# A change to a kernel

A Trainium2 kernel in raw Bass. Each change is traced through the code before it is run; then its result is given, and at the end why.

## The inputs

From the reference program:

~~~python
kernel_name = 'mk_xattn_ffn_d2_seqx_r8_5e05f7'
~~~

The reference program's inputs, by name, type and shape:

~~~text
x: float32 [128, 64, 128]
ctx_1024: float32 [128, 64, 128]
mask_BxS2_bf0: bool [128, 64]
L0_xattn_Wq: float32 [128, 128]
L0_xattn_bq: float32 [128]
L0_xattn_Wk: float32 [128, 128]
L0_xattn_bk: float32 [128]
L0_xattn_Wv: float32 [128, 128]
L0_xattn_bv: float32 [128]
L0_xattn_Wo: float32 [128, 128]
L0_xattn_bo: float32 [128]
L0_ffn_norm_scale: float32 [128]
L0_ffn_gate_w: float32 [32, 128]
L0_ffn_gate_b: float32 [32]
L0_ffn_w1: float32 [32, 256, 128]
L0_ffn_b1: float32 [32, 256]
L0_ffn_w2: float32 [32, 128, 128]
L0_ffn_b2: float32 [32, 128]
L1_xattn_Wq: float32 [128, 128]
L1_xattn_bq: float32 [128]
L1_xattn_Wk: float32 [128, 128]
L1_xattn_bk: float32 [128]
L1_xattn_Wv: float32 [128, 128]
L1_xattn_bv: float32 [128]
L1_xattn_Wo: float32 [128, 128]
L1_xattn_bo: float32 [128]
L1_ffn_gate_w: float32 [8, 128]
L1_ffn_w1: float32 [8, 352, 128]
L1_ffn_w3: float32 [8, 352, 128]
L1_ffn_w2: float32 [8, 128, 352]
~~~

## The kernel

This version passes the check below. Parts that the changes do not touch are left out, as marked.

~~~python
from contextlib import ExitStack
from functools import partial
import concourse.bass as bass
from concourse import mybir
F32 = mybir.dt.float32
BF16 = mybir.dt.bfloat16
F16 = mybir.dt.float16
I32 = mybir.dt.int32
U32 = mybir.dt.uint32
U8 = mybir.dt.uint8
ALU = mybir.AluOpType
ACT = mybir.ActivationFunctionType
AX = mybir.AxisListType
P = 128
B, S, D = 128, 64, 128
HEADS = 16
HD = D // HEADS
TOKENS = B * S
TILES = TOKENS // P
ITERS = TILES // 2
UNITS = 4
# ... lines 22 to 24 left out
E0, K0, F0 = 32, 4, 128
# ... lines 26 to 28 left out
SLOT_TILES = [TOKENS * K0 // P + E0, TOKENS * K1 // P + 2 * E1]
# ... lines 30 to 36 left out
class Step:
    def __init__(self, m, c, base=0):
        self.m, self.c, self.base = m, c, base
        self.n = m * 2 + c
        self.half = m + c // 2
        self.par = c % 2
        self.g = self.n + base
    def at(self, k):
        return Step(self.m, self.c + k, self.base)
    def first(self, k):
        return isinstance(self.g, int) and self.g < k
class Quad(Step):
    def __init__(self, m4, c, base=0):
# ... lines 50 to 53 left out
    def at(self, k):
        return Quad(self.m4, self.c + k, self.base)
class Oct(Step):
    def __init__(self, m8, c, base=0):
# ... lines 58 to 62 left out
    def at(self, k):
        return Oct(self.m8, self.c + k, self.base)
def hold(eng, sem, value):
    eng.wait_ge(sem, value)
    eng.nop(nofuse=True)
def build(nc, a, out, ts, ys, bias_parts):
    with ExitStack() as ctx:
        def sb(name, shape, dt=F32):
            return ctx.enter_context(nc.sbuf_tensor(name, shape, dt))
        def sem(name):
            return ctx.enter_context(nc.semaphore(name))
        bank = [ctx.enter_context(nc.psum_tensor(f"bank{i}", [P, 512], F32)) for i in range(8)]
        X = sb("X", [P, TILES, D])
# ... lines 76 to 84 left out
        ident = sb("ident", [P, P])
        head_of = sb("head_of", [P, 4])
        before = sb("before", [P, P], BF16)
        ones_b = sb("ones_b", [P, P], BF16)
# ... lines 89 to 98 left out
        bo3 = [sb(f"bo3_{q}", [P, D], BF16) for q in range(2)]
# ... lines 100 to 107 left out
        def carve(width, dt=F32):
            lo = place[0]
            place[0] += width if dt in (F32, I32, U32) else (width + 1) // 2
            assert place[0] <= ARENA, place[0]
            v = arena[:, lo:place[0]]
            return v if dt == F32 else v.bitcast(dt)
# ... lines 114 to 116 left out
        def carve2(width, dt=F32):
            return [carve(width, dt) for _ in range(2)]
# ... lines 119 to 139 left out
        with nc.Block() as block:
# ... lines 141 to 178 left out
            def _(dve):
# ... lines 180 to 198 left out
                nc.vector.tensor_scalar(mask_rows[:].rearrange("b i s -> b (i s)"), mask_u8, MASKED, None,
                                        ALU.mult).then_inc(setup_dve, 1)
                dve.wait_ge(bv_wo, 1)
                nc.vector.tensor_tensor(bo_f.rearrange("p (l d) -> p l d", l=2),
                                        bank[0][:, 0:2 * D].rearrange("p (l d) -> p l d", l=2), bias_r[:],
                                        ALU.add).then_inc(bo_split, 1)
# ... lines 205 to 216 left out
                for c in (1, 2):
                    dve.wait_ge(bo_split, 5 + 2 * c)
                    for q in range(2):
                        nc.vector.scalar_tensor_tensor(bo3[q][:], bo_p[c][:, q * D:(q + 1) * D], ident[:, c:c + 1],
                                                       bo3[q][:], ALU.mult, ALU.add).then_inc(bo_split, 1)
# ... lines 222 to 234 left out
                pool.wait_ge(setup_pool, 2)
        x_rows = a["x"].rearrange("b s d -> (b s) d").rearrange("(i p) d -> p i d", p=P)
        ctx_rows = a["ctx_1024"].rearrange("b s d -> (b s) d").rearrange("(i p) d -> p i d", p=P)
        ts_rows = ts.rearrange("(i p) d -> p i d", p=P)
        ys_rows = ys.rearrange("(g c p) d -> g p c d", c=GROUP, p=P)
# ... lines 240 to 252 stand in the diff
            ctx_t = carve2(2 * D)
            xn = carve2(2 * D)
            CX = carve2(4 * D)
            QKs = carve2(4 * D)
            Qt, Kt = [v[:, 0:2 * D] for v in QKs], [v[:, 2 * D:4 * D] for v in QKs]
            QKe, QKr = (carve(4 * D), carve(4 * D)) if layer else (None, None)
            Kbd, Qbd = carve2(1024), carve2(1024)
            Mk = None if layer else carve2(2 * S, BF16)
            mxT = carve(2 * P)
            Pt = [carve(512) for _ in range(UNITS)]
            rec = carve(2 * D)
            aoT = carve2(2 * D)
# ... lines 265 to 273 stand in the diff
            gw = gate_w[:, E0:E0 + E1] if layer else gate_w[:, 0:E0]
            U_, O_, R_, M_, P_ = bank[0:4], bank[4], bank[5], bank[6], bank[7]
            base = layer * ITERS
            def tiles(buf, i):
                return buf[:, bass.ds(i.n * 2, 2), :]
            def bodies(eng, body):
                at = lambda n: body(Step(0, n, base), lambda k: 0 <= n + k < ITERS)
                for n in range(-4, 4):
                    at(n)
# ... lines 283 to 289 stand in the diff
                def _(sp):
                    def load(i):
                        q = i.par
                        if not i.first(2):
                            sp.wait_ge(s["cx_psum"], i.g - 1)
                        if not layer:
                            sp.dma_start(tiles(X, i), x_rows[:, bass.ds(i.n * 2, 2), :]).then_inc(x_in[q], 16)
                        sp.dma_start(ctx_t[q].rearrange("p (i d) -> p i d", i=2),
                                     ctx_rows[:, bass.ds(i.n * 2, 2), :]).then_inc(ctx_in[q], 16)
                    def store(i):
                        sp.wait_ge(s["t_ready"], i.g + 1)
# ... lines 301 to 307 left out
                    with sp.Fori(STORE_LAG // 2, ITERS // 2) as m:
                        for c in range(2):
                            load(Step(m, c, base))
                            store(Step(m, c - STORE_LAG, base))
                    for n in range(ITERS - STORE_LAG, ITERS):
                        store(Step(0, n, base))
                    for q in range(2):
                        sp.wait_ge(t_stored[q], 16 * (ITERS + base) // 2)
                    if layer:
# ... lines 317 to 334 stand in the diff
                            hold(pool, s["moments_a"], i.g + 1)
                            nc.gpsimd.tensor_scalar(ve, small["mv_a"][i.par].rearrange("p (i c) -> p i c", i=2)[:, :, 1],
                                                    EPS, None, ALU.add).then_inc(s["eps_a"], 1)
                        pool.wait_ge(s["eps_a"], i.g + 1)
                        nc.gpsimd.tensor_tensor(rs, ve, power[:, 0:2], ALU.pow).then_inc(s["rstd_a"], 1)
                    def spread(i, dst, src, done):
                        nc.gpsimd.tensor_tensor(
# ... lines 342 to 344 left out
                            ALU.mult).then_inc(s[done], 1)
                    def scale_outputs(i):
# ... lines 347 to 350 left out
                        w = 2 if layer else 4
                        if not layer:
                            hold(pool, s["moments_r"], i.g + 1)
                            nc.gpsimd.tensor_scalar(ve[:, 2:4], var, 1.0 + EPS, EPS * EPS, ALU.mult, ALU.add)
                            nc.gpsimd.tensor_scalar(ve[:, 0:2], var, EPS, None, ALU.add).then_inc(s["pool_r"], 1)
# ... lines 356 to 362 stand in the diff
                            nm.unsqueeze(1).broadcast_to([P, w // 2, 2]), ALU.mult)
                        if not layer:
                            last = nc.gpsimd.tensor_scalar(small["rs1"][q], rs[:, 0:2], 1.0, None, ALU.add)
                        last.then_inc(s["rstd_r"], 1)
                    def keep_top(i):
                        hold(pool, s["chosen"], i.g + 1)
                        nc.gpsimd.tensor_copy(tiles(top, i), tp[i.par].rearrange("p (i e) -> p i e", i=2))
                        nc.gpsimd.tensor_copy(tiles(top_at, i), ta[i.par].rearrange("p (i e) -> p i e", i=2)
                                              ).then_inc(s["top_kept"], 1)
                    def body(i, on):
                        ex, nx, pp, p3 = i.at(2), i.at(1), i.at(-2), i.at(-3)
# ... lines 374 to 377 left out
                        if on(1):
                            if not nx.first(2):
                                pool.wait_ge(s["t_psum"], (nx.g - 1) * UNITS)
                            pool.nop(nofuse=True)
                            nc.gpsimd.tensor_copy(Mk[nx.par].rearrange("p (i s) -> p i s", i=2),
                                                  tiles(mask_rows, nx)).then_inc(s["mask_here"], 1)
                            pool.wait_ge(s["keys"], nx.n + 1)
                            spread(nx, Kbd, Kt, "kbd")
                            pool.wait_ge(s["queries"], nx.n + 1)
# ... lines 387 to 410 stand in the diff
                def _(dve):
                    def stats(i, st, mv, stats_sem, moments_sem):
                        q = i.par
                        for j in range(2):
                            nc.vector.bn_stats(st[q][:, 6 * j:6 * j + 6],
                                               X[:, bass.ds(i.n * 2 + j, 1), :].rearrange("p i d -> p (i d)")
                                               ).then_inc(s[stats_sem], 1)
                        hold(dve, s[stats_sem], i.g * 2 + 2)
                        for j in range(2):
                            last = nc.vector.bn_aggr(mv[q][:, 2 * j:2 * j + 2], st[q][:, 6 * j:6 * j + 6])
                        last.then_inc(s[moments_sem], 1)
                        if layer:
                            hold(dve, s[moments_sem], i.g + 1)
# ... lines 424 to 433 stand in the diff
                            last = nc.vector.tensor_scalar(
                                dst[q][:, j * D:(j + 1) * D],
                                X[:, bass.ds(i.n * 2 + j, 1), :].rearrange("p i d -> p (i d)"),
                                mv[q][:, 2 * j:2 * j + 1], rs[q][:, j:j + 1], ALU.subtract, ALU.mult)
                        return last
                    def score_unit(i, r):
                        g4 = i.g * UNITS
                        dve.wait_ge(s["score_psum"], g4 + r + 1)
                        nc.vector.tensor_reduce(mx[:].rearrange("p (w c) -> p w c", w=2)[:, :, 32 * r:32 * r + 4],
                                                U_[r][:, :].rearrange("p (w j k) -> p w j k", w=2, j=4), AX.X, ALU.max
                                                ).then_inc(s["score_max"], 1)
                    def max_rows(i):
                        dve.wait_ge(s["mx_psum"], i.g + 1)
                        nc.vector.tensor_copy(mxT, R_[:, 0:2 * P]).then_inc(s["mx_here"], 1)
                    def read_logits(i):
                        dve.wait_ge(s["gate_psum"], i.g + 1)
                        src = R_[:, 0:2 * n_e].rearrange("p (i e) -> p i e", i=2)
                        q = i.par
                        dst = lg[q][:, 0:2 * n_e].rearrange("p (i e) -> p i e", i=2)
                        if layer:
                            nc.vector.tensor_copy(dst, src).then_inc(s["logits"], 1)
                        else:
                            nc.vector.tensor_tensor(dst, src, gate_b[:].unsqueeze(1).broadcast_to([P, 2, E0]),
                                                    ALU.add).then_inc(s["logits"], 1)
                    def choose(i):
                        q = i.par
                        if not i.first(2):
                            dve.wait_ge(s["top_kept"], i.g - 1)
                        hold(dve, s["logits"], i.g + 1)
                        for j in range(2):
                            nc.vector.max(tp[q][:, 8 * j:8 * j + 8], lg[q][:, j * n_e:(j + 1) * n_e]
                                          ).then_inc(s["top8"], 1)
                        hold(dve, s["top8"], i.g * 2 + 2)
                        for j in range(2):
                            last = nc.vector.max_index(ta[q][:, 8 * j:8 * j + 8], tp[q][:, 8 * j:8 * j + 8],
                                                       lg[q][:, j * n_e:(j + 1) * n_e])
                        last.then_inc(s["chosen"], 1)
                    def divide(i):
                        q = i.par
                        dve.wait_ge(s["o_psum"], i.g + 1)
                        nc.vector.reciprocal(rec, O_[:, 2 * D:4 * D]).then_inc(s["o_recip"], 1)
                        dve.wait_ge(s["o_recip"], i.g + 1)
                        nc.vector.tensor_tensor(aoT[q], O_[:, 0:2 * D], rec, ALU.mult).then_inc(s["o_normed"], 1)
                    def weigh(i, buf, src, b0, b1, tab, done):
                        for h, b in ((0, b0), (1, b1)):
                            at = slice(h * 2 * D, (h + 1) * 2 * D)
                            last = nc.vector.scalar_tensor_tensor(
                                buf[:, at].rearrange("p (b s) -> p b s", s=S),
                                src[:, at].rearrange("p (b s) -> p b s", s=S), b,
                                tab[:].unsqueeze(1).broadcast_to([P, 4, S]), ALU.add, ALU.mult)
                        last.then_inc(s[done], 1)
                    def rotate(i):
                        dve.wait_ge(s["rot_psum"], i.n + 1)
# ... lines 487 to 499 stand in the diff
                                score_unit(i, r)
# ... lines 501 to 528 stand in the diff
                        act.wait_ge(s["t_psum"], i.g * UNITS + r + 1)
                        nc.scalar.activation(Pt[r], U_[r][:, :], ACT.Exp, scale=SCALE).then_inc(s["probs"], 1)
                    def projections(i):
                        if layer:
                            act.wait_ge(s["rope"], i.n + 1)
                            for dst, src, done in ((Kbd, Kt, "kbd"), (Qbd, Qt, "qbd")):
                                for j in range(4):
                                    last = nc.scalar.activation(
                                        dst[i.par].rearrange("p (b j k) -> p b j k", b=4, j=4)[:, :, j, :],
                                        src[i.par].rearrange("p (b k) -> p b k", b=4), ACT.Copy,
                                        scale=head_of[:, j:j + 1])
                                last.then_inc(s[done], 1)
                        else:
                            act.wait_ge(s["qk_psum"], i.n + 1)
                            nc.scalar.activation(Kt[i.par], P_[:, 2 * D:4 * D], ACT.Identity, bias=bk
                                                 ).then_inc(s["keys"], 1)
                            nc.scalar.activation(Qt[i.par], P_[:, 0:2 * D], ACT.Identity, bias=bq
                                                 ).then_inc(s["queries"], 1)
                    def place_values(i):
                        act.wait_ge(s["v_psum"], i.g + 1)
# ... lines 549 to 555 left out
                        last.then_inc(s["vbd"], 1)
                    def expert_rows(i):
                        q = i.par
                        act.wait_ge(s["rstd_r"], i.g + 1)
                        if not i.first(2):
                            act.wait_ge(t_stored[q], 16 * (i.half + base // 2))
                            act.wait_ge(s["tt_psum"], i.g - 1)
                        act.nop(nofuse=True)
                        mm, rs = small["mm"][q], small["rs_r"][q]
                        c = 0 if layer else 2
                        for j in range(2):
                            last = nc.scalar.activation(
                                t[q][:, j * D:(j + 1) * D],
                                X[:, bass.ds(i.n * 2 + j, 1), :].rearrange("p i d -> p (i d)"), ACT.Identity,
                                bias=mm[:, c + j:c + j + 1], scale=rs[:, c + j:c + j + 1])
                        last.then_inc(s["t_ready"], 1)
                    def add_normalised(i):
                        q = i.par
                        act.wait_ge(s["t_ready"], i.g + 1)
                        act.nop(nofuse=True)
                        for j in range(2):
# ... lines 577 to 602 stand in the diff
                    tiles_rb = [(r, b) for b in range(2) for r in range(UNITS)]
                    def scores(i):
                        pe.wait_ge(s["kbd"], i.g + 1)
                        pe.wait_ge(s["rope"] if layer else s["queries"], i.n + 1)
                        if not i.first(1):
                            pe.wait_ge(s["probs"], i.g * UNITS)
                        if not layer:
                            pe.wait_ge(s["mask_here"], i.n + 1)
# ... lines 611 to 630 left out
                    def maxima(i):
                        pe.wait_ge(s["score_max"], (i.g + 1) * UNITS)
                        for w in range(2):
                            last = nc.tensor.transpose(R_[:, w * P:(w + 1) * P], mx[:, w * P:(w + 1) * P], ident[:])
                        last.then_inc(s["mx_psum"], 1)
                    def turned(i):
# ... lines 637 to 663 left out
                    def values(i):
                        pe.wait_ge(s["vbd"], i.g + 1)
                        pe.wait_ge(s["probs"], (i.g + 1) * UNITS)
                        if not i.first(1):
                            pe.wait_ge(s["o_normed"], i.g)
# ... lines 669 to 685 left out
                    def inputs(i):
                        q = i.par
                        pe.wait_ge(ctx_in[q], (i.half + i.base // 2 + 1) * 16)
                        pe.wait_ge(s["normed"], i.g + 1)
                        for w in range(2):
                            nc.tensor.transpose(M_[:, w * P:(w + 1) * P], ctx_t[q][:, w * P:(w + 1) * P], ident[:])
                        for w in range(2):
                            last = nc.tensor.transpose(M_[:, (2 + w) * P:(3 + w) * P],
                                                       xn[q][:, w * P:(w + 1) * P], ident[:])
                        last.then_inc(s["cx_psum"], 1)
                    def projections(i, out_, wq, wk, done):
# ... lines 697 to 704 stand in the diff
                            values(pv)
                        if on(1):
                            pe.wait_ge(s["cx"], nx.g + 1)
# ... lines 708 to 766 stand in the diff
        ranks = sem("ranks")
        expo = sem("expo")
        at_least = sem("at_least")
        owner = sem("owner")
        slot_iota = sem("slot_iota")
# ... lines 772 to 914 left out
        def invert(layer):
# ... lines 916 to 929 left out
            with nc.Block() as block:
# ... lines 931 to 981 left out
                def _(act):
# ... lines 983 to 986 left out
                    for n in range(PAIRS):
# ... lines 988 to 991 left out
                        for j in range(2):
                            at = (2 * n + j) % QUARTER
                            last = nc.scalar.activation(
                                by_id[c].rearrange("p (i k s) -> p i k s", i=2, k=K)[:, j, :, :],
                                hot_low[c].rearrange("p (i s k) -> p i k s", i=2, k=K)[:, j, :, :], ACT.Copy,
                                scale=ids[:, at:at + 1])
# ... lines 998 to 1066 left out
        def gather_and_store(block, XE, YE, groups, base, final=None):
# ... lines 1068 to 1092 left out
            def _(pool):
# ... lines 1094 to 1096 left out
                def gather(i, j):
# ... lines 1098 to 1170 left out
        def experts0():
# ... lines 1172 to 1180 left out
            with nc.Block() as block:
                gather_and_store(block, XE, YE, groups, 0)
                @block.tensor
                def _(pe):
                    held = [ctx.enter_context(pe.register(f"experts{q}")) for q in range(2)]
                    def hidden(i, half, own):
# ... lines 1187 to 1191 left out
                        for c in (2 * half, 2 * half + 1):
                            x_e = own[c]
                            h = H_[2 * i.par + half][:, 256 * (c % 2):256 * (c % 2) + 256]
                            nc.tensor.matmul(h, ones_b[:], b12[:, bass.ds(x_e, 1), 0:256], start=True, stop=False,
                                             skip_group_check=True)
# ... lines 1197 to 1199 left out
                    def body(i, ahead, main, behind):
                        nx, pv = i.at(1), i.at(-1)
# ... lines 1202 to 1219 left out
                        if behind:
# ... lines 1221 to 1224 left out
                            for c in range(GROUP):
# ... lines 1226 to 1229 left out
                                last = nc.tensor.matmul(y, AT[pv.par][:, c * P:(c + 1) * P],
                                                        W0b[:, bass.ds(x_e, 1), :], start=False, stop=True,
                                                        skip_group_check=True)
# ... lines 1233 to 1235 left out
                def _(act):
                    def body(i, ahead, main, behind):
                        nx, pv = i.at(1), i.at(-1)
# ... lines 1239 to 1249 left out
                def _(dve):
# ... lines 1251 to 1263 left out
                    def body(i, ahead, main, behind):
                        nx, pv = i.at(1), i.at(-1)
# ... lines 1266 to 1432 left out
        def finish():
            place[0] = 0
            gb, gi, res = final_buffers()
# ... lines 1436 to 1458 left out
def kernel(**inputs):
# ... lines 1460 to 1468 left out
    half = np.arange(D).reshape(HEADS, 2, HD // 2)[:, ::-1].reshape(-1)
# ... lines 1470 to 1501 left out
    ts = nc.dram_tensor("expert_rows", (TOKENS, ROW), F32, kind="Internal").ap()
    ys = nc.dram_tensor("slot_results", (SLOT_TILES[0] * P, D), F32, kind="Internal").ap()
# ... lines 1504 to 1507 left out
~~~

## The check

Each version is built for the chip and then run in the instruction-level simulator with its race detector on. The run must end, and the outputs must be finite and agree with the reference within bounds. A version can fail by a data race, a semaphore race, a deadlock, NaN or inf, wrong values, a read of memory that it has not written, or a refusal by the build. The simulator fills memory that was never written with NaN and refuses most reads of bytes that still belong to an earlier tile.

## Change 1, to the kernel above

~~~diff
--- before.py
+++ after.py
@@ -240,13 +240,13 @@
         x_in = [sem(f"x_in{q}") for q in range(2)]
         ctx_in = [sem(f"ctx_in{q}") for q in range(2)]
         t_stored = [sem(f"t_stored{q}") for q in range(2)]
-        summed_in = [[sem(f"summed_in{k}_{q}") for q in range(2)] for k in range(K0)]
+        gathered = [sem(f"gathered{q}") for q in range(2)]
         weights_out = sem("weights_out")
         names = ("stats_a", "moments_a", "eps_a", "rstd_a", "normed", "cx_psum", "cx", "v_psum", "vbd", "qk_psum",
                  "qk", "rot_psum", "rot", "keys", "queries", "rope", "kbd", "qbd", "score_psum", "score_max", "mx_psum",
                  "mx_here", "t_psum", "probs", "o_psum", "o_recip", "o_normed", "wo_psum",
-                 "added", "stats_r", "moments_r", "pool_r", "rstd_r", "mean_r", "t_ready", "tt_psum", "tt",
-                 "gate_psum", "logits", "top8", "chosen", "top_kept", "neg_mean", "mask_here")
+                 "added", "stats_r", "moments_r", "pool_r", "rstd_r", "mean_r", "neg_r", "t_ready", "tt_psum", "tt",
+                 "gate_psum", "logits", "top8", "chosen", "top_kept", "row_sum", "combined", "mask_here", "mean_a")
         s = {n: sem(n) for n in names}
         def attention(layer):
             place[0] = 0
@@ -265,9 +265,12 @@
             t = carve2(2 * D)
             tT = carve2(2 * D)
             lg, tp, ta = carve2(2 * (E1 if layer else E0)), carve2(16), carve2(16, U32)
-            small = {n: carve2(w) for n, w in (("st_a", 12), ("mv_a", 4), ("ve_a", 2), ("rs_a", 2), ("st_r", 12),
+            small = {n: carve2(w) for n, w in (("st_a", 12), ("mv_a", 4), ("ve_a", 2), ("rs_a", 2), ("mm_a", 2), ("st_r", 12),
                                                ("mv_r", 4), ("ve_r", 4), ("rs_r", 4), ("nm", 2), ("mm", 4),
                                                ("rs1", 2))}
+            gb = carve2(2 * K0 * D) if layer else None
+            rows_sum = carve(2 * D) if layer else None
+            late = 3 if layer else 2
             wq, wk, wv, wo = (Wm[:, 4 * layer + n, :] for n in range(4))
             bq, bk = bias_t[:, 2 * layer:2 * layer + 1], bias_t[:, 2 * layer + 1:2 * layer + 2]
             n_e = E1 if layer else E0
@@ -283,7 +286,7 @@
                 with eng.Fori(2, (ITERS - 4) // 2) as m:
                     for c in range(2):
                         body(Step(m, c, base), lambda k: True)
-                for n in range(ITERS - 4, ITERS + 3):
+                for n in range(ITERS - 4, ITERS + 4):
                     at(n)
             with nc.Block() as block:
                 @block.sync
@@ -317,18 +320,15 @@
                         sp.wait_ge(expert_in, 64)
                 @block.gpsimd
                 def _(pool):
-                    def sum_rows(i, k):
-                        if k > 0:
-                            hold(pool, summed_in[k - 1][i.par], (i.half + 1) * 32)
-                        if k == K0 - 1 and i.n >= 2:
-                            hold(pool, summed_in[k][i.par], i.half * 32)
+                    def gather(i, k):
+                        if k == 0 and i.n >= 2:
+                            hold(pool, s["combined"], i.n - 1)
                         for j in range(2):
-                            at = i.n * 2 + j
+                            at, to = i.n * 2 + j, (j * K0 + k) * D
                             nc.gpsimd.indirect_dma_start(
-                                out=X[:, at:at + 1, :].rearrange("p i d -> p (i d)"), out_offset=None, in_=ys,
+                                out=gb[i.par][:, to:to + D], out_offset=None, in_=ys,
                                 in_offset=bass.IndirectOffsetOnAxis(ap=slot[:, at, k:k + 1], axis=0),
-                                compute_op=ALU.add,
-                            ).then_inc(summed_in[k][i.par], 16)
+                            ).then_inc(gathered[i.par], 16)
                     def scale_inputs(i):
                         ve, rs = small["ve_a"][i.par], small["rs_a"][i.par]
                         if not layer:
@@ -356,7 +356,9 @@
                             nc.gpsimd.tensor_scalar(nm, mean, -1.0, None, ALU.mult).then_inc(s["mean_r"], 1)
                         pool.wait_ge(s["pool_r"], i.g + 1)
                         nc.gpsimd.tensor_tensor(rs[:, 0:w], ve[:, 0:w], power[:, 0:w], ALU.pow).then_inc(s["mean_r"], 1)
-                        pool.wait_ge(s["mean_r"], i.g * 2 + 2)
+                        if layer:
+                            pool.wait_ge(s["neg_r"], i.n + 1)
+                        pool.wait_ge(s["mean_r"], i.n + 1 + 2 * ITERS if layer else i.n * 2 + 2)
                         last = nc.gpsimd.tensor_tensor(
                             small["mm"][q][:, 0:w].rearrange("p (c i) -> p c i", i=2),
                             rs[:, 0:w].rearrange("p (c i) -> p c i", i=2),
@@ -387,24 +389,24 @@
                             spread(nx, Qbd, Qt, "qbd")
                         if on(-3):
                             keep_top(p3)
-                    def body_with_sums(i, on):
+                    def body_with_gathers(i, on):
                         if on(5):
-                            sum_rows(i.at(5), 0)
+                            gather(i.at(5), 0)
                         if on(-2):
                             scale_outputs(i.at(-2))
-                        if on(4):
-                            sum_rows(i.at(4), 2)
-                        if on(2):
-                            scale_inputs(i.at(2))
-                        if on(-3):
-                            keep_top(i.at(-3))
                         if on(5):
-                            sum_rows(i.at(5), 1)
-                        if on(4):
-                            sum_rows(i.at(4), 3)
+                            gather(i.at(5), 1)
+                        if on(3):
+                            scale_inputs(i.at(3))
+                        if on(5):
+                            gather(i.at(5), 2)
+                        if on(-4):
+                            keep_top(i.at(-4))
+                        if on(5):
+                            gather(i.at(5), 3)
                     if layer:
-                        for n in range(-5, ITERS + 3):
-                            body_with_sums(Step(0, n, base), lambda k: 0 <= n + k < ITERS)
+                        for n in range(-5, ITERS + 4):
+                            body_with_gathers(Step(0, n, base), lambda k: 0 <= n + k < ITERS)
                     else:
                         bodies(pool, body)
                 @block.vector
@@ -424,10 +426,27 @@
                             moments = mv[q].rearrange("p (i c) -> p i c", i=2)
                             if mv is small["mv_r"]:
                                 nc.vector.tensor_scalar(small["nm"][q], moments[:, :, 0], -1.0, None, ALU.mult
-                                                        ).then_inc(s["mean_r"], 1)
+                                                        ).then_inc(s["neg_r"], 1)
                             nc.vector.tensor_scalar((small["ve_r"] if mv is small["mv_r"] else small["ve_a"])[q][:, 0:2],
                                                     moments[:, :, 1], EPS, None, ALU.add
                                                     ).then_inc(s["pool_r" if mv is small["mv_r"] else "eps_a"], 1)
+                    def combine(i):
+                        q = i.par
+                        hold(dve, gathered[q], (i.half + 1) * 16 * 2 * K0)
+                        nc.vector.tensor_reduce(rows_sum.rearrange("p (i d) -> p i d", i=2),
+                                                gb[q].rearrange("p (i k d) -> p i d k", i=2, k=K0), AX.X, ALU.add
+                                                ).then_inc(s["row_sum"], 1)
+                        hold(dve, s["row_sum"], i.n + 1)
+                        nc.vector.tensor_tensor(tiles(X, i), tiles(X, i), rows_sum.rearrange("p (i d) -> p i d", i=2),
+                                                ALU.add).then_inc(s["combined"], 1)
+                    def offsets(i):
+                        q = i.par
+                        dve.wait_ge(s["rstd_a"], i.g + 1)
+                        for j in range(2):
+                            last = nc.vector.tensor_scalar(
+                                small["mm_a"][q][:, j:j + 1], small["mv_a"][q][:, 2 * j:2 * j + 1],
+                                small["rs_a"][q][:, j:j + 1], -1.0, ALU.mult, ALU.mult)
+                        last.then_inc(s["mean_a"], 1)
                     def normalise(i, dst, mv, rs):
                         q = i.par
                         for j in range(2):
@@ -487,13 +506,17 @@
                         weigh(i, QKr, M_, bias_t[:, 4:5], bias_t[:, 5:6], sin, "rot")
                         dve.wait_ge(s["rot"], i.n + 1)
                         nc.vector.tensor_tensor(QKs[i.par], QKe, QKr, ALU.add).then_inc(s["rope"], 1)
+                    def add_output(i):
+                        hold(dve, s["wo_psum"], i.g + 1)
+                        nc.vector.tensor_tensor(tiles(X, i), R_[:, 0:2 * D].rearrange("p (i d) -> p i d", i=2),
+                                                tiles(X, i), ALU.add).then_inc(s["added"], 1)
+                    def output_stats(i):
+                        hold(dve, s["added"], i.g + 1)
+                        stats(i, small["st_r"], small["mv_r"], "stats_r", "moments_r")
                     def body(i, on):
-                        ex, nx, pv, pp = i.at(2), i.at(1), i.at(-1), i.at(-2)
+                        ex, pv, pp = i.at(2), i.at(-1), i.at(-2)
                         if on(2):
-                            if layer:
-                                hold(dve, summed_in[K0 - 1][ex.par], (ex.half + 1) * 32)
-                            else:
-                                hold(dve, x_in[ex.par], (ex.half + 1) * 16)
+                            hold(dve, x_in[ex.par], (ex.half + 1) * 16)
                             stats(ex, small["st_a"], small["mv_a"], "stats_a", "moments_a")
                         if on(0):
                             for r in range(UNITS):
@@ -501,28 +524,47 @@
                             max_rows(i)
                         if on(-1):
                             divide(pv)
-                        if layer and on(1):
+                        if on(2):
+                            offsets(ex)
+                        if on(-1):
+                            add_output(pv)
+                        if on(-2):
+                            read_logits(pp)
+                        if on(-1):
+                            output_stats(pv)
+                        if on(-2):
+                            choose(pp)
+                    def body_with_sums(i, on):
+                        ex, nx, pv, p3 = i.at(2), i.at(1), i.at(-1), i.at(-3)
+                        if on(3):
+                            hold(dve, s["combined"], i.at(3).n + 1)
+                            stats(i.at(3), small["st_a"], small["mv_a"], "stats_a", "moments_a")
+                        if on(0):
+                            for r in range(UNITS):
+                                score_unit(i, r)
+                            max_rows(i)
+                        if on(-1):
+                            divide(pv)
+                        if on(1):
                             dve.wait_ge(s["qk_psum"], nx.g + 1)
                             if not (isinstance(nx.n, int) and nx.n < 1):
                                 dve.wait_ge(s["rope"], nx.n)
                             weigh(nx, QKe, P_, bq, bk, cos, "qk")
-                        if layer and on(1):
                             rotate(nx)
+                        if on(-3):
+                            read_logits(p3)
                         if on(2):
                             hold(dve, s["rstd_a"], ex.g + 1)
                             normalise(ex, xn, small["mv_a"], small["rs_a"]).then_inc(s["normed"], 1)
                         if on(-1):
-                            hold(dve, s["wo_psum"], pv.g + 1)
-                            nc.vector.tensor_tensor(tiles(X, pv), R_[:, 0:2 * D].rearrange("p (i d) -> p i d", i=2),
-                                                    tiles(X, pv), ALU.add).then_inc(s["added"], 1)
-                        if on(-2):
-                            read_logits(pp)
+                            add_output(pv)
+                        if on(-3):
+                            choose(p3)
                         if on(-1):
-                            hold(dve, s["added"], pv.g + 1)
-                            stats(pv, small["st_r"], small["mv_r"], "stats_r", "moments_r")
-                        if on(-2):
-                            choose(pp)
-                    bodies(dve, body)
+                            output_stats(pv)
+                        if on(4):
+                            combine(i.at(4))
+                    bodies(dve, body_with_sums if layer else body)
                 @block.scalar
                 def _(act):
                     def exps(i, r):
@@ -577,26 +619,38 @@
                             xt = X[:, bass.ds(i.n * 2 + j, 1), :].rearrange("p i d -> p (i d)")
                             nc.scalar.activation(xt, xt, ACT.Identity, bias=small["mm"][q][:, j:j + 1],
                                                  scale=small["rs1"][q][:, j:j + 1])
+                    def normalise(i):
+                        q = i.par
+                        act.wait_ge(s["mean_a"], i.g + 1)
+                        act.nop(nofuse=True)
+                        for j in range(2):
+                            last = nc.scalar.activation(
+                                xn[q][:, j * D:(j + 1) * D],
+                                X[:, bass.ds(i.n * 2 + j, 1), :].rearrange("p i d -> p (i d)"), ACT.Identity,
+                                bias=small["mm_a"][q][:, j:j + 1], scale=small["rs_a"][q][:, j:j + 1])
+                        last.then_inc(s["normed"], 1)
                     def body(i, on):
-                        nx, pp = i.at(1), i.at(-2)
+                        ex, nx, old = i.at(2), i.at(1), i.at(-late)
                         if on(1):
                             act.wait_ge(s["cx_psum"], nx.g + 1)
                             nc.scalar.activation(CX[nx.par], M_[:, :], ACT.Copy).then_inc(s["cx"], 1)
                         if on(0):
                             place_values(i)
-                        if on(-2):
-                            expert_rows(pp)
-                            act.wait_ge(s["tt_psum"], pp.g + 1)
-                            nc.scalar.activation(tT[pp.par], M_[:, 0:2 * D], ACT.Copy).then_inc(s["tt"], 1)
+                        if on(-late):
+                            expert_rows(old)
+                            act.wait_ge(s["tt_psum"], old.g + 1)
+                            nc.scalar.activation(tT[old.par], M_[:, 0:2 * D], ACT.Copy).then_inc(s["tt"], 1)
                         if on(1) and not layer:
                             projections(nx)
-                        if on(-2) and not layer:
-                            add_normalised(pp)
+                        if on(-late) and not layer:
+                            add_normalised(old)
                         if on(0):
                             for r in range(UNITS):
                                 exps(i, r)
                         if on(1) and layer:
                             projections(nx)
+                        if on(2) and not layer:
+                            normalise(ex)
                     bodies(act, body)
                 @block.tensor
                 def _(pe):
@@ -697,8 +751,73 @@
                         nc.tensor.matmul(out_[:, 0:2 * D], wq, CX[i.par][:, 2 * D:4 * D], start=True, stop=True)
                         nc.tensor.matmul(out_[:, 2 * D:4 * D], wk, CX[i.par][:, 0:2 * D], start=True, stop=True
                                          ).then_inc(done, 1)
+                    def next_values(i):
+                        pe.wait_ge(s["qk"] if layer else s["queries"], i.n + 1)
+                        for b in range(4):
+                            for u in range(2):
+                                last = nc.tensor.matmul(P_[64 * u:64 * u + 64, b * P:(b + 1) * P],
+                                                        CX[i.par][:, b * S:(b + 1) * S], wv, start=True, stop=True)
+                        last.then_inc(s["v_psum"], 1)
+                    def output(i):
+                        pe.wait_ge(s["o_normed"], i.g + 1)
+                        nc.tensor.matmul(R_[:, 0:2 * D].rearrange("p (w d) -> p w d", w=2), ones_b[:],
+                                         bo3[layer][:].unsqueeze(1).broadcast_to([P, 2, D]), start=True, stop=False,
+                                         skip_group_check=True)
+                        for w in range(2):
+                            last = nc.tensor.matmul(R_[:, w * P:(w + 1) * P],
+                                                    aoT[i.par][:, w * P:(w + 1) * P], wo, start=False, stop=True,
+                                                    skip_group_check=True)
+                        last.then_inc(s["wo_psum"], 1)
+                    def rows_turned(i):
+                        pe.wait_ge(s["t_ready"], i.g + 1)
+                        for w in range(2):
+                            last = nc.tensor.transpose(M_[:, w * P:(w + 1) * P],
+                                                       t[i.par][:, w * P:(w + 1) * P], ident[:])
+                        last.then_inc(s["tt_psum"], 1)
+                    def gate(i):
+                        pe.wait_ge(s["tt"], i.g + 1)
+                        for w in range(2):
+                            last = nc.tensor.matmul(R_[:, w * n_e:(w + 1) * n_e],
+                                                    tT[i.par][:, w * P:(w + 1) * P], gw, start=True, stop=True)
+                        last.then_inc(s["gate_psum"], 1)
                     def body(i, on):
-                        ex, nx, pv, pp = (i.at(k) for k in (2, 1, -1, -2))
+                        nx, pv, pp = (i.at(k) for k in (1, -1, -2))
+                        if on(0):
+                            scores(i)
+                        if on(1):
+                            if on(-3):
+                                pe.wait_ge(s["tt"], pp.g)
+                            inputs(nx)
+                        if on(-1):
+                            values(pv)
+                        if on(1):
+                            pe.wait_ge(s["cx"], nx.g + 1)
+                            if on(0):
+                                pe.wait_ge(s["vbd"], i.g + 1)
+                            projections(nx, P_, wq, wk, s["qk_psum"])
+                        if on(-2):
+                            rows_turned(pp)
+                        if on(0):
+                            if on(-3):
+                                pe.wait_ge(s["logits"], pp.g)
+                            elif on(-1):
+                                pe.wait_ge(s["added"], pv.g)
+                            maxima(i)
+                            turned(i)
+                        if on(-1):
+                            if not on(0) and on(-3):
+                                pe.wait_ge(s["logits"], pp.g)
+                            output(pv)
+                        if on(1):
+                            next_values(nx)
+                        if on(-2):
+                            if on(-1):
+                                pe.wait_ge(s["added"], pv.g + 1)
+                            else:
+                                pe.wait_ge(s["logits"], pp.g)
+                            gate(pp)
+                    def body_with_rotation(i, on):
+                        ex, nx, pv, p3 = (i.at(k) for k in (2, 1, -1, -3))
                         if on(0):
                             scores(i)
                         if on(-1):
@@ -708,59 +827,32 @@
                             if on(0):
                                 pe.wait_ge(s["vbd"], i.g + 1)
                             projections(nx, P_, wq, wk, s["qk_psum"])
+                        if on(-3):
+                            rows_turned(p3)
                         if on(-2):
-                            pe.wait_ge(s["t_ready"], pp.g + 1)
-                            for w in range(2):
-                                last = nc.tensor.transpose(M_[:, w * P:(w + 1) * P],
-                                                           t[pp.par][:, w * P:(w + 1) * P], ident[:])
-                            last.then_inc(s["tt_psum"], 1)
+                            pe.wait_ge(s["added"], pv.g)
                         if on(0):
-                            if on(-3):
-                                pe.wait_ge(s["logits"], pp.g)
-                            elif on(-1):
-                                pe.wait_ge(s["added"], pv.g)
                             maxima(i)
                             turned(i)
-                        if layer and on(1):
-                            if on(-2):
-                                pe.wait_ge(s["tt"], pp.g + 1)
+                        if on(1):
+                            if on(-3):
+                                pe.wait_ge(s["tt"], p3.g + 1)
                             projections(nx, M_, Wm[:, 8, :], Wm[:, 9, :], s["rot_psum"])
+                        if on(-3):
+                            if not on(-2):
+                                pe.wait_ge(s["logits"], p3.g)
+                            gate(p3)
                         if on(1):
-                            pe.wait_ge(s["qk"] if layer else s["queries"], nx.n + 1)
-                            for b in range(4):
-                                for u in range(2):
-                                    last = nc.tensor.matmul(P_[64 * u:64 * u + 64, b * P:(b + 1) * P],
-                                                            CX[nx.par][:, b * S:(b + 1) * S], wv, start=True, stop=True)
-                            last.then_inc(s["v_psum"], 1)
+                            next_values(nx)
                         if on(-1):
-                            pe.wait_ge(s["o_normed"], pv.g + 1)
-                            if not on(0) and on(-3):
-                                pe.wait_ge(s["logits"], pp.g)
-                            nc.tensor.matmul(R_[:, 0:2 * D].rearrange("p (w d) -> p w d", w=2), ones_b[:],
-                                             bo3[layer][:].unsqueeze(1).broadcast_to([P, 2, D]), start=True, stop=False,
-                                             skip_group_check=True)
-                            for w in range(2):
-                                last = nc.tensor.matmul(R_[:, w * P:(w + 1) * P],
-                                                        aoT[pv.par][:, w * P:(w + 1) * P], wo, start=False, stop=True,
-                                                        skip_group_check=True)
-                            last.then_inc(s["wo_psum"], 1)
-                        if on(-2):
-                            pe.wait_ge(s["tt"], pp.g + 1)
-                            if on(-1):
-                                pe.wait_ge(s["added"], pv.g + 1)
-                            else:
-                                pe.wait_ge(s["logits"], pp.g)
-                            for w in range(2):
-                                last = nc.tensor.matmul(R_[:, w * n_e:(w + 1) * n_e],
-                                                        tT[pp.par][:, w * P:(w + 1) * P], gw, start=True, stop=True)
-                            last.then_inc(s["gate_psum"], 1)
+                            if on(-3):
+                                pe.wait_ge(s["logits"], p3.g + 1)
+                            output(pv)
                         if on(2):
-                            if layer and on(1):
+                            if on(1):
                                 pe.wait_ge(s["rot"], nx.n + 1)
-                            elif on(-2):
-                                pe.wait_ge(s["tt"], pp.g + 1)
                             inputs(ex)
-                    bodies(pe, body)
+                    bodies(pe, body_with_rotation if layer else body)
         chain = sem("chain")
         chained = [0]
         hot = sem("hot")
~~~

### Trace

1. Hunks in order.
- Semaphores: `summed_in` becomes `gathered` (one per parity). `neg_r`, `row_sum`, `combined` and `mean_a` are new, and `neg_mean` goes.
- Arena: `mm_a` is added, layer 1 gains `gb` and `rows_sum`, and `late` is 3 or 2.
- `bodies`: the epilogue runs to ITERS+3.
- Pool: `sum_rows` becomes `gather` into `gb`, the `mean_r` waits change, and `body_with_gathers` replaces the sums body.
- DVE: `combine`, `offsets`, `add_output`, `output_stats`, and one body per layer.
- ACT: `normalise` for layer 0 (writes `xn`), and `old` replaces `pp`.
- PE: helpers factored out, with one body per layer over banks M_, P_, R_.

2. Trip counts. TILES = 64 and ITERS = 32. `bodies` runs n = -4..3, then m = 2..13 (n = 4..27), then 28..35. `combine(i.at(4))` covers 0 at n=-4, 31 at n=27. `choose(p3)` reaches 31 at n=34. The pool runs -5..35, so `gather` starts at 0 and `keep_top(i.at(-4))` ends at 31. All are complete.

3. `gathered` counts. Each i issues 2·4 DMAs of 16, which is 128. `combine` holds `(i.half + 1) * 16 * 2 * K0` = 128, 256, ..., 2048. Can the DMAs of i+2 fill i's count? `hold(pool, s["combined"], i.n - 1)` keeps gather(i) behind combine(i-2), and k = 1..3 follow it on the same queue. The full count therefore means that i alone has landed. The same hold protects `gb[par]` against overwriting.

4. Combine layout. `to = (j*K0+k)*D` matches `(i k d)`. The reduce runs over k innermost into [p, i, d], fp32 in SBUF. `hold(dve, s["row_sum"], i.n + 1)` orders the add after the reduce. X(i) is then read by stats behind `combined`. The old path accumulated the same rows into X, so the sum is the same up to rounding order.

5. `mean_r`. Layer 0 makes two pool increments per i, 64 in all, with waits at n·2+2. Layer 1 makes one (the pow), with waits at n+1+64. DVE's negated mean now counts on `neg_r`, waited at n+1. Each semaphore has one incrementing engine inside a block, so no mixed increment can meet the wait.

6. Layer 0 `xn` moves to ACT. `offsets` gives -mean·rstd after `rstd_a`; `mean_a` gates ACT, and bias plus scale gives (x-mean)·rstd. Can `rs_a` or `mm_a` of parity q be overwritten for ex before ACT normalise(ex-2) has read them? On i=0, DVE stats(2) comes straight after offsets(1), which looks open. But it first holds x_in for load(2), and SP issues that load after `sp.wait_ge(s["cx_psum"], i.g - 1)`, value 1, so inputs(0) has run, which waited on normed(0). The same chain serves every i. For `xn` itself, ACT has waited `cx_psum` for nx before writing ex.

7. Layer 0 progress. PE body(i) inputs(i+1) needs normed(i+1) from the end of ACT body(i-1). That needs DVE offsets(i+1) in DVE body(i-1), behind divide(i-2), whose values(i-2) sits in PE body(i-1). Everything points backwards, so there is no cycle.

8. Layer 0 banks.
- M_: inputs(nx) follows `tt` ≥ pp.g, so M_ has been read into tT(i-3); rows_turned(pp) follows `cx`. At i=31 the `tt` wait is skipped, but gate(28) in body(30) already waited `tt`.
- R_: maxima waits logits ≥ i-2, gate waits added(pv), and output waits `o_normed`, which DVE raises after `max_rows` in order.

9. Layer 1 bank M_. Order per body: rows_turned(p3), rotation(nx), inputs(ex). rows_turned follows `cx`(nx). At i=31 that wait is absent and rotation(31) was the last writer; is DVE's read of it finished? scores(31) waits `rope` ≥ 32, which is raised after `rot`(31). Rotation waits tt(p3), and inputs waits rot(nx). At i=-2 inputs(0) needs no `rot` wait, as nothing was rotated.

10. Layer 1 bank R_. maxima waits added ≥ pv.g (output(i-2) read); the logits of i-4 were waited before that output. gate(p3) follows `turned`; the body of `turned` is left out, and whether it waits `mx_here` is not printed. The old body put R_ writes behind the same call, and DVE's in-order `divide` covers output(pv). At i=32 and 33 `added` ≥ pv.g covers gate, and at i=34 logits ≥ p3.g does.

11. Layer 1 small buffers. `nm` and `ve_r` of i-1 are written in DVE body(i); their pool reader is scale_outputs(i-3). `read_logits(p3)` comes earlier in that body, and gate_psum(i-3) depends on tt, t_ready and rstd_r(i-3). `mm` and `rs_r` written for i-2 wait pool_r(i-2), raised in DVE body(i-1) after read_logits(i-4), so expert_rows(i-4) has read them. `mv_a` holds i+2 and i+3 at once, of opposite parity. `ve_a`(i+1) was consumed before DVE held rstd_a(i+1).

12. Layer 1 progress. Pool body(i) opens needing combine(i+3), the end of DVE body(i-1). That body needs rstd_a(i+1) and top_kept for i-6, both from pool body(i-2). DVE combine(i+4) needs gathers from pool body(i-1), which itself needs only DVE body(i-2) and stats(i+2) in DVE body(i-1). There is no cycle.

13. SP with `late` = 3. PE inputs(i+2) needs load(i+2), behind store(i+1-STORE_LAG). The constant is left out. With lag 2 the old kernel would already have waited on ACT body(i+1), which waits cx_psum(i+2), a deadlock; the loop bounds imply an even lag. It is then at least 4, so t_ready(i-3) comes from ACT body(i), before anything that needs inputs(i+2).

14. Space. Layer 1 grows by 2048+256+4 words, about 9 KiB. ARENA is left out, so the sum against it cannot be formed. Other uses of `summed_in` in unprinted lines cannot be seen.

15. Operands. Bias and scale are [P,1] fp32 pointers, which the Trainium skill allows for ACTIVATE. `offsets` mixes a pointer and an immediate on DVE. Its wait precedes the first op, and DVE is strict FIFO.

16. Weighing. No fault is found. The riskiest new access is the overwrite of `rs_a`/`mm_a` at the first trips, closed by SP's `cx_psum` wait before the x load. The remaining doubt is the unseen arena size. The forecast is a pass.

Verdict before the run: it passes the check (chance of passing: 80 in 100).

### Result

The version passed the check. It also gave the right result on a Trainium2 chip.

## Why change 1 passed

A near version failed with a semaphore race:

~~~text
SemaphoreRace: DVE (I-8745) increments semaphore 151:mean_r from 66 to 67 and is not ordered after Pool (I-7571)'s wait for it >= 66, which can be met by Pool (I-7569) (incremented it to 66) and also by this update: on hardware the wait may pass after either.
~~~

From that version to this one:

~~~diff
--- before.py
+++ after.py
@@ -246,5 +246,5 @@
                  "qk", "rot_psum", "rot", "keys", "queries", "rope", "kbd", "qbd", "score_psum", "score_max", "mx_psum",
                  "mx_here", "t_psum", "probs", "o_psum", "o_recip", "o_normed", "wo_psum",
-                 "added", "stats_r", "moments_r", "pool_r", "rstd_r", "mean_r", "t_ready", "tt_psum", "tt",
+                 "added", "stats_r", "moments_r", "pool_r", "rstd_r", "mean_r", "neg_r", "t_ready", "tt_psum", "tt",
                  "gate_psum", "logits", "top8", "chosen", "top_kept", "row_sum", "combined", "mask_here", "mean_a")
         s = {n: sem(n) for n in names}
@@ -357,5 +357,7 @@
                         pool.wait_ge(s["pool_r"], i.g + 1)
                         nc.gpsimd.tensor_tensor(rs[:, 0:w], ve[:, 0:w], power[:, 0:w], ALU.pow).then_inc(s["mean_r"], 1)
-                        pool.wait_ge(s["mean_r"], i.g * 2 + 2)
+                        if layer:
+                            pool.wait_ge(s["neg_r"], i.n + 1)
+                        pool.wait_ge(s["mean_r"], i.n + 1 + 2 * ITERS if layer else i.n * 2 + 2)
                         last = nc.gpsimd.tensor_tensor(
                             small["mm"][q][:, 0:w].rearrange("p (c i) -> p c i", i=2),
@@ -425,5 +427,5 @@
                             if mv is small["mv_r"]:
                                 nc.vector.tensor_scalar(small["nm"][q], moments[:, :, 0], -1.0, None, ALU.mult
-                                                        ).then_inc(s["mean_r"], 1)
+                                                        ).then_inc(s["neg_r"], 1)
                             nc.vector.tensor_scalar((small["ve_r"] if mv is small["mv_r"] else small["ve_a"])[q][:, 0:2],
                                                     moments[:, :, 1], EPS, None, ALU.add
~~~

The easiest thing to break was Pool's wait between the `ALU.pow` and the product into `mm`. In the near version, layer 1 had DVE's negated mean and Pool's pow both incrementing `mean_r`, and Pool waited for `i.g * 2 + 2`. At the first layer-1 trip `i.g` is 32. Layer 0 leaves 64, DVE's first makes 65 and Pool's pow makes 66. DVE's increment to 67, the next trip's mean, is ordered neither after that wait nor after the pow's increment that the wait counts, so two DVE increments could also reach 66 without the pow. The message states this rule.

Before the change the same sharing was safe. `read_logits(pp)` came ahead of `stats(pv, ...)` on DVE, and its `gate_psum` wait depends on `rstd_r` of the trip before, which Pool raises after that wait. Layer 1 now has `read_logits(p3)`, one trip older: the mean of trip 1 comes in body 2, the logits of trip 0 only in body 3.

The version that passes sends DVE's increment to `s["neg_r"]`, waited at `i.n + 1`. `mean_r` in layer 1 is raised by Pool alone, waited at `i.n + 1 + 2 * ITERS`, so 65 at the first trip, after layer 0's 64. Each wait has one producer, in order.

The trace in hindsight. The forecast was right. Step 5 decided it: it recounts `mean_r` as 64 plus one per trip and moves DVE's part to `neg_r`, which removes the fault in the near version's message. It does not say that the later `read_logits(p3)` is what made the sharing unsafe, and step 16 ranks `rs_a`/`mm_a` as the riskiest instead. Steps 10, 13 and 14 rested on left-out lines: the body of `turned`, the value of `STORE_LAG` and the size of `ARENA`. The result settles these for this version: it built, ended and raced nowhere in the simulator, and the chip run was right. The 9232 added bytes fit.

To carry over. When a change makes a consumer lag one trip further behind, check each semaphore incremented by two engines: the older lag may have been the only thing ordering one engine's next increment after the other's wait.
